# A change to a kernel

A Trainium2 kernel in Tile. Each change is traced through the code before it is run; then its result is given, and at the end why.

## The inputs

The reference program's inputs, by name, type and shape:

~~~text
x: float32 [2, 128, 64, 64]
L0_conv_ln1_w: float32 [128]
L0_conv_w_qkv: float32 [640, 128]
L0_conv_w_dw: float32 [640, 1, 3, 3]
L0_conv_temperature: float32 [4, 1, 1]
L0_conv_w_po: float32 [128, 128]
L0_conv_ln2_w: float32 [128]
L0_conv_w_proj: float32 [128, 128]
L0_conv_b_proj: float32 [128]
L1_conv_w2: float32 [128, 128, 1, 3]
L1_conv_p6w: float32 [1, 128, 7, 1]
L1_conv_w7: float32 [128, 1, 1, 5]
L1_conv_w8: float32 [128, 1, 5, 5]
L1_conv_p9w: float32 [1, 1, 7, 128]
L2_conv_kr_w: float32 [32, 32, 64, 33]
L2_conv_kr_x: float32 [32, 32, 64, 33]
L2_conv_kr_y: float32 [32, 32, 64, 33]
L2_conv_kr_z: float32 [32, 32, 64, 33]
L2_conv_ki_w: float32 [32, 32, 64, 33]
L2_conv_ki_x: float32 [32, 32, 64, 33]
L2_conv_ki_y: float32 [32, 32, 64, 33]
L2_conv_ki_z: float32 [32, 32, 64, 33]
L3_conv_wq: float32 [128, 128]
L3_conv_bq: float32 [128]
L3_conv_wk: float32 [128, 128]
L3_conv_bk: float32 [128]
L3_conv_wv: float32 [128, 128]
L3_conv_bv: float32 [128]
~~~

## The kernel

This version passes the check below. Parts that the changes do not touch are left out, as marked.

~~~python
import math
from contextlib import ExitStack, contextmanager
import numpy as np
import concourse.bass as bass
import concourse.tile as tile
from concourse import mybir
from concourse._compat import with_exitstack
F32 = mybir.dt.float32
AF = mybir.ActivationFunctionType
ALU = mybir.AluOpType
AX = mybir.AxisListType
PSUM = bass.MemoryType.PSUM
B, C, H, W = 2, 128, 64, 64
S = H * W
CH = 512
NCH = S // CH
ROWS = CH // W
NQT = S // 128
FW = W // 2 + 1
FH = H // 2 + 1
FROWS = 4
NF = FROWS * FW
def _blocks():
    f8 = np.float64
    k = {}
    k["ident"] = np.eye(128)
    k["group"] = np.kron(np.eye(32), np.full((4, 4), 0.25))
    k["center"] = np.eye(128) - 1.0 / 128
    k["mean"] = np.full((128, 128), 1.0 / 128)
    first = dict(k)
    k = {}
    ang = 2 * np.pi * np.outer(np.arange(H), np.arange(FH)) / H
# ... lines 33 to 41 stand in the diff
    inv = np.stack([np.concatenate([c, s], 1), np.concatenate([-s, c], 1)], 1).reshape(2 * FW, 2 * W)
    k["inv_w"] = inv
    k["inv_w_mirror"] = inv * np.repeat([1.0, -1.0], W)
    ang = 2 * np.pi * np.outer(np.arange(FH), np.arange(H)) / H
    k["inv_h"] = np.stack([np.cos(ang), -np.sin(ang)], 1).reshape(2 * FH, H) / (H * W)
    second = dict(k)
    k = {}
    sel = np.zeros((2, 128, 64))
# ... lines 50 to 54 left out
    k["upper"] = np.repeat([0.0, 1.0] * 4, 16).reshape(128, 1)
    k["sign"] = 1 - 2 * k["upper"]
    third = dict(k)
    return first, second, third
def _packed(blocks):
    where, at, parts = {}, 0, []
# ... lines 61 to 67 left out
_CONSTS = [_packed(b) for b in _blocks()]
def _load_consts(nc, pool, src, n):
    array, where = _CONSTS[n]
# ... lines 71 to 78 left out
    for n, _ in enumerate(main):
        if n % every == every - 1:
            next(side, None)
    for _ in side:
        pass
def _group_stats(nc, pool, psum_tile, x, cst, eps_t):
    st = pool.tile([128, NCH, 6], F32, tag="gn_st", name="gn_st")
# ... lines 86 to 135 left out
        pt = ps_pool.tile([128, 2, CH], F32, tag="sp", name="ps_maxt")
# ... lines 137 to 142 left out
def _attn_pass(nc, p_pool, ps_pool, acc_pool, blocks, q, k, values, hs, d, nh, done):
    waiting = []
    acc = [None]
    def multiply(qb, kt, p, w):
        if kt == 0 and p == 0:
            acc[0] = acc_pool.tile([128, CH], F32, tag="acc", name="ps_acc")
# ... lines 149 to 159 left out
    for qb in range(NCH):
        qm = blocks[qb % len(blocks)]
        _own_rows(nc, qm, q, slice(qb * CH, (qb + 1) * CH), hs, d + 1, nh)
        for kt in range(NQT):
            for p in range(0, nh, 2):
# ... lines 165 to 173 left out
                w = p_pool.tile([128, 2, CH], F32, tag="weights", name="weights")
                nc.scalar.activation(w, ps, AF.Exp)
                waiting.append((qb, kt, p, w))
                if len(waiting) > 1:
                    multiply(*waiting.pop(0))
                yield
    for x in waiting:
# ... lines 181 to 183 left out
def _layer0_general(ctx, tc, X, a, cst, eps5):
    nc = tc.nc
    HS, D, NH = 64, 32, 2
    one = ctx.enter_context(tc.tile_pool(name="l0_one", bufs=1))
    small = ctx.enter_context(tc.tile_pool(name="l0_small", bufs=2))
# ... lines 189 to 192 left out
    def acc():
        return accp.tile([128, CH], F32, tag="acc", name="ps_acc")
    ident = cst["ident"]
# ... lines 196 to 208 left out
    with tc.tile_pool(name="l0_w", bufs=2) as wp:
# ... lines 210 to 238 left out
        ps = acc()
# ... lines 240 to 258 left out
    for b in range(B):
        x = X[:, b, :]
        with tc.tile_pool(name="l0_xn", bufs=1) as xp, tc.tile_pool(name="l0_ch", bufs=5) as cp:
# ... lines 262 to 376 left out
        with tc.tile_pool(name="l0_p", bufs=3) as pp, tc.tile_pool(name="l0_fin", bufs=5) as cp:
            q_blocks = _zero_blocks(nc, cp, 2, NH, CH, "q_block")
            def attend(t):
                def values(kt, j):
                    return vt[:, kt, t, j : j + 2, :].rearrange("p a d -> p (a d)")
                def done(qb, ac):
# ... lines 383 to 389 left out
                    rows = slice(64 * t, 64 * t + 64)
# ... lines 391 to 403 left out
            for c in range(NCH):
# ... lines 405 to 412 left out
                pz = acc()
                nc.tensor.matmul(pz, w_pr, yn, start=True, stop=True)
                nc.vector.scalar_tensor_tensor(x[:, cols], pz, b_pr, x[:, cols], ALU.add, ALU.add)
def _skewed(first, second, n, depth=1):
    waiting = []
    for i in range(n + depth):
        if i < n:
            waiting.append((i, first(i)))
        if i >= depth:
            second(*waiting.pop(0))
ON_TILES = [(0, s) for s in (0, 1, 3, 4)] + [(1, s) for s in range(4)]
@with_exitstack
def _layer1(ctx, tc, X, a, cst, here=None, there=None):
    nc = tc.nc
    ctx.enter_context(_in_order(tc))
    one = ctx.enter_context(tc.tile_pool(name="l1_one", bufs=1))
    two = ctx.enter_context(tc.tile_pool(name="l1_two", bufs=2))
    psp = ctx.enter_context(tc.tile_pool(name="l1_ps", bufs=6, space=PSUM))
    pcp = ctx.enter_context(tc.tile_pool(name="l1_pc", bufs=2, space=PSUM))
    ident = cst["ident"]
    def bank():
        return psp.tile([128, CH], F32, tag="bank", name="ps_bank")
# ... lines 435 to 443 left out
    nc.sync.dma_start(p9.rearrange("p k c -> p (k c)"), a["L1_conv_p9w"].to_broadcast([128, 7 * C]))
    mhalf = one.tile([128, 1], F32, name="mhalf")
    nc.vector.memset(mhalf, -0.5)
    d7 = one.tile([128, C], F32, name="d7")
    dg = one.tile([128, 8, 32], F32, name="dg")
    def prepared():
        nc.vector.tensor_scalar_mul(p6, p6, -1.0 / (math.sqrt(S) * math.sqrt(7 * C)))
        nc.vector.tensor_scalar_mul(d7, ident, w7[:, 2:3])
        fold = one.tile([128, 32], F32, name="fold")
        nc.vector.tensor_reduce(fold, ident.rearrange("p (j i) -> p i j", j=4), AX.X, ALU.add)
        for t, (w, s) in enumerate(ON_TILES):
            nc.vector.tensor_scalar_mul(dg[:, t, :], fold, (w7, w8)[w][:, s : s + 1])
    GP, TW = W + 8, W + 4
# ... lines 457 to 464 stand in the diff
        g = two.tile([128, H + 8, GP], F32, name="g")
        nc.gpsimd.memset(g[:, 0:4, :], 0.0)
        nc.gpsimd.memset(g[:, H + 4 : H + 8, :], 0.0)
        nc.gpsimd.memset(g[:, 4 : H + 4, 0:4], 0.0)
        nc.gpsimd.memset(g[:, 4 : H + 4, W + 4 : W + 8], 0.0)
        for c in range(NCH):
            r = slice(c * ROWS, (c + 1) * ROWS)
            _normalized(
                nc,
                g[:, 4 + c * ROWS : 4 + (c + 1) * ROWS, 4 : W + 4],
                xi[:, r, :],
                st[:, 0:1],
                st[:, 1:2],
            )
        return g
# ... lines 480 to 540 left out
    def on_tiles(g, t2, n):
        ps = [bank() for _ in range(4)]
        for t, (w, s) in enumerate(ON_TILES):
            for c in range(4):
                h0 = n * H // 2 + c * ROWS
                for r in range(4):
                    rows, to = slice(32 * r, 32 * r + 32), slice(32 * c, 32 * c + 32)
# ... lines 548 to 566 left out
    def weights(t3, swapped):
        t9 = two.tile([128, 7, C], F32, name="t9")
        for k in range(7):
            got = t3[:, 6 - k, :] if k > 2 else swapped[:, k * C : (k + 1) * C]
# ... lines 571 to 575 left out
    def combined(t9, t2, c):
        ps = bank()
# ... lines 578 to 584 left out
            )
        return ps
    def added(b, lo, x):
        to = X[:, b, lo : lo + x.free_size()]
        nc.vector.tensor_add(to, x, to)
# ... lines 590 to 598 stand in the diff
    t9 = [weights(*x) for x in t3]
    rest = taps(1, g[1])
    steps = iter(())
    for b in range(B):
        for c in range(NCH):
            if c in (0, 2):
                z = on_tiles(g[b], t2[b], c // 2)
# ... lines 606 to 646 stand in the diff
        name="l2_aps", bufs=4, space=PSUM
    ) as aps:
        def stats(b, st):
            return _stats_steps(
                nc,
                ap,
                lambda: aps.tile([128, CH], F32, tag="pt", name="ps_stat"),
                X[:, b, :],
                cst,
                mhalf,
                st,
            )
        st = here
        if st is None:
            st = ap.tile([128, 2], F32, tag="st", name="st")
            for _ in stats(0, st):
                pass
        for b in range(B):
# ... lines 665 to 668 left out
            if b + 1 < B:
                st = ap.tile([128, 2], F32, tag="st", name="st")
                steps = stats(b + 1, st)
# ... lines 672 to 677 left out
                pt = aps.tile([128, CH], F32, tag="pt", name="ps_pt")
# ... lines 679 to 687 left out
            def transformed(i, gt):
                py = aps.tile([128, CH], F32, tag="py", name="ps_py")
                for n in range(2):
                    nc.tensor.matmul(
                        py[:, n * 4 * FH : (n + 1) * 4 * FH],
                        gt[:, n * 128 : (n + 1) * 128],
                        k["fwd_h"],
                        start=True,
                        stop=True,
                    )
                nc.vector.tensor_copy(
                    y[:, b, :, :, 4 * i : 4 * i + 4].rearrange("p f c w -> p w c f"),
                    py[:, : 8 * FH].rearrange("p (w c f) -> p w c f", w=4, c=2),
                )
            _skewed(columns, transformed, W // 4)
# ... lines 703 to 785 stand in the diff
                pt = bank()
# ... lines 787 to 793 stand in the diff
                pzt = two.tile([2 * FW, 4, 4, 32], F32, name="pzt", bufs=4)
                nc.scalar.copy(
                    pzt.rearrange("p g r o -> p r g o"),
                    pt[: 2 * FW, :].rearrange("p (r g o) -> p r g o", r=4, g=4),
                )
                got.append(pzt)
                yield
        def back(kb, direct, image):
            for b in range(B):
                pq = bank()
                for j in range(4):
                    m = 4 * kb + 1 + j
                    both = m != FH - 1
                    to = pq[:, j * 128 : (j + 1) * 128]
                    lhs = direct[b][:, j].rearrange("p r o -> p (r o)")
                    nc.tensor.matmul(to, lhs, k["inv_w"], start=True, stop=not both)
                    if both:
                        lhs = image[b][:, 3 - j].rearrange("p r o -> p (r o)")
                        nc.tensor.matmul(to, lhs, k["inv_w_mirror"], start=False, stop=True)
                m = 4 * kb + 1
                nc.vector.tensor_copy(
                    y[:, b, m : m + 4, :, :].rearrange("p m c w -> p (m c w)"), pq
                )
                yield
                if kb == BLOCKS2 - 1:
                    pq = bank()
                    lhs = image[b][:, 0].rearrange("p r o -> p (r o)")
                    nc.tensor.matmul(pq[:, :128], lhs, k["inv_w"], start=True, stop=True)
                    nc.vector.tensor_copy(
                        y[:, b, 0, :, :].rearrange("p c w -> p (c w)"), pq[:, :128]
                    )
                    yield
        def chain(*gens):
            for g in gens:
                yield from g
# ... lines 829 to 857 stand in the diff
    ) as cps:
        for b in range(B):
            xi = X[:, b, :].rearrange("p (h w) -> p h w", w=W)
            def turned_back(i):
                pt = cps.tile([128, CH], F32, tag="pt", name="ps_pt")
                for n in range(4):
                    nc.tensor.transpose(
                        pt[: 2 * FH, n * 128 : (n + 1) * 128],
                        y[:, b, :, :, 4 * i + n].rearrange("p f c -> p (f c)"),
                        ident,
                    )
                next(steps, None)
                zt = cp.tile([2 * FH, 4, 128], F32, name="zt")
                nc.scalar.copy(zt.rearrange("p i c -> p (i c)"), pt[: 2 * FH, :])
# ... lines 872 to 882 left out
            steps = iter(())
            if there is not None and b == 1:
                steps = _stats_steps(
                    nc,
                    cp,
                    lambda: cps.tile([128, CH], F32, tag="pt", name="ps_stat"),
# ... lines 889 to 895 left out
def _layer3_general(ctx, tc, X, a, cst, src, out, eps5):
# ... lines 897 to 899 left out
    one = ctx.enter_context(tc.tile_pool(name="l3_one", bufs=1))
    qkp = ctx.enter_context(tc.tile_pool(name="l3_qk", bufs=2))
    two = ctx.enter_context(tc.tile_pool(name="l3_two", bufs=2))
    pp = ctx.enter_context(tc.tile_pool(name="l3_p", bufs=3))
    spp = ctx.enter_context(tc.tile_pool(name="l3_sp", bufs=3, space=PSUM))
    accp = ctx.enter_context(tc.tile_pool(name="l3_acc", bufs=2, space=PSUM))
    ident = cst["ident"]
# ... lines 907 to 944 left out
    def all_values(g):
        vt = one.tile([128, NQT, 4, 3, 16], F32, tag="vt", name="vt")
        for kt in range(0, NQT, 4):
            ps = sp()
            for i in range(4):
                got = ps[:, i // 2, (i % 2) * 192 : (i % 2 + 1) * 192]
# ... lines 951 to 953 left out
            for i in range(4):
                got = ps[:, i // 2, (i % 2) * 192 : (i % 2 + 1) * 192]
                to = vt[:, kt + i].rearrange("p g a d -> p (g a d)")
                nc.vector.tensor_add(to, got, bv)
        return vt
    def attend(b, t, q, k, vt):
        rows = slice(64 * t, 64 * t + 64)
# ... lines 961 to 963 left out
        def done(qb, ac):
# ... lines 965 to 983 left out
    for _ in top(*qk[0]):
# ... lines 985 to 1006 left out
def _in_order(tc):
    block = tc.nc.cur_bb.bb.instructions
    start, last = len(block), {}
# ... lines 1010 to 1022 left out
def _attn_four(nc, p_pool, ps_pool, q, k, multiply):
    waiting = []
    for qb in range(NCH):
        for kt in range(NQT):
            ps = [ps_pool.tile([128, 2, CH], F32, tag="sp", name="ps_s") for _ in range(2)]
            for j in range(4):
                rows = slice(32 * j, 32 * j + 32)
# ... lines 1030 to 1036 left out
            w = p_pool.tile([128, 4, CH], F32, tag="weights", name="weights")
            for p in range(2):
                nc.scalar.activation(w[:, 2 * p : 2 * p + 2, :], ps[p], AF.Exp)
            waiting.append((qb, kt, w))
            if len(waiting) > 1:
                multiply(*waiting.pop(0))
            yield
    for x in waiting:
# ... lines 1045 to 1050 left out
        nc.gpsimd.memset(t[32 * j : 32 * j + 32, 32 * j : 32 * j + 32], 1.0)
    return t
def _power(nc, pool, out, x, least, add, exponent):
    nc.vector.tensor_scalar(out, x, least, add, ALU.max, ALU.add)
    nc.gpsimd.tensor_tensor(out, out, exponent.to_broadcast(list(out.shape)), ALU.pow)
def _stats_steps(nc, pool, psum_tile, x, cst, mhalf, got):
# ... lines 1057 to 1064 stand in the diff
    pm = psum_tile()
    nc.tensor.matmul(pm[:, 0:1], cst["group"], mv[:, 0:1], start=True, stop=True)
    mean = got[:, 0:1]
    nc.vector.tensor_copy(mean, pm[:, 0:1])
    d = pool.tile([128, 1], F32, tag="gn_d", name="gn_d")
    nc.vector.tensor_sub(d, mv[:, 0:1], mean)
    e = pool.tile([128, 1], F32, tag="gn_e", name="gn_e")
    nc.vector.scalar_tensor_tensor(e, d, d, mv[:, 1:2], ALU.mult, ALU.add)
    yield
    pv = psum_tile()
    nc.tensor.matmul(pv[:, 0:1], cst["group"], e, start=True, stop=True)
    _power(nc, pool, got[:, 1:2], pv[:, 0:1], 0.0, 1e-5, mhalf)
    yield
def _group_stats_pow(nc, pool, psum_tile, x, cst, mhalf):
    got = pool.tile([128, 2], F32, tag="gn_got", name="gn_got")
    for _ in _stats_steps(nc, pool, psum_tile, x, cst, mhalf, got):
# ... lines 1081 to 1087 stand in the diff
    cp = ctx.enter_context(tc.tile_pool(name="f0_ch", bufs=2))
    spp = ctx.enter_context(tc.tile_pool(name="f0_sp", bufs=3, space=PSUM))
    accp = ctx.enter_context(tc.tile_pool(name="f0_acc", bufs=1, space=PSUM))
    def sp():
        return spp.tile([128, 2, CH], F32, tag="sp", name="ps_sp")
    def acc(n):
        return accp.tile([128, CH], F32, tag=f"acc{n}", name=f"ps_acc{n}")
    ident = cst["ident"]
    mhalf = one.tile([128, 1], F32, name="mhalf")
    nc.vector.memset(mhalf, -0.5)
# ... lines 1098 to 1126 left out
    def spread(y):
        st = small.tile([128, 4, 6], F32, tag="ln_st", name="ln_st")
# ... lines 1129 to 1136 left out
    def scaled(y, r):
        out = cp.tile([128, 4, C], F32, tag="y", name="y")
        nc.vector.tensor_mul(out, y, r.unsqueeze(2).to_broadcast([128, 4, C]))
        return out
    def normalize(b):
# ... lines 1142 to 1146 left out
        turned, r, y = {}, {}, {}
        for c in range(NCH + 3):
# ... lines 1149 to 1153 left out
            if c < NCH:
# ... lines 1155 to 1163 left out
                turned[c] = cp.tile([128, 4, C], F32, tag="gt", name="gt", bufs=3)
# ... lines 1165 to 1173 left out
    def pointwise(pad, grp, half):
# ... lines 1175 to 1178 left out
        first, to = (0, 1) if half == 0 else (H // 2 - 1, 0)
        for r0 in range(0, H // 2 + 1, 2 * ROWS):
            n = min(2 * ROWS, H // 2 + 1 - r0)
            ps = sp() if n > 1 else acc(0).rearrange("p (o c) -> p o c", o=1)
            for i in range(0, n, ROWS):
                rows = min(ROWS, n - i)
# ... lines 1185 to 1196 left out
    def depthwise(grp, pad):
        ps = [sp() for _ in range(2)]
        for t in range(9):
            for c in range(4):
                for r in range(4):
                    rows, to = slice(32 * r, 32 * r + 32), slice(32 * c, 32 * c + 32)
# ... lines 1203 to 1211 left out
    def copy(out, in_):
        turn[0] += 1
        (nc.scalar.copy if turn[0] % 2 else nc.vector.tensor_copy)(out, in_)
# ... lines 1215 to 1224 left out
        for half in range(2):
# ... lines 1226 to 1247 left out
    def products(pool, qk, half, gram):
        tok = {}
        for r in range(5):
            if r < 4:
                ps = sp()
                for n in range(2):
                    for t in range(4):
                        nc.tensor.transpose(
                            ps[:, n, t * 128 : (t + 1) * 128],
                            qk[:, n, r, t * 128 : (t + 1) * 128],
                            ident,
                        )
                tok[r] = pool.tile([128, 2, CH], F32, tag="tok", name="tok", bufs=2)
                copy(tok[r], ps)
            if r >= 1:
                x = tok.pop(r - 1)
                for t in range(4):
                    nc.tensor.matmul(
                        gram[:, (r - 1) * 128 : r * 128],
                        x[:, 1, t * 128 : (t + 1) * 128],
                        x[:, 0, t * 128 : (t + 1) * 128],
                        start=(half == 0 and r == 1 and t == 0),
                        stop=(half == 1 and r == 4 and t == 3),
                    )
            yield
    def convolutions(pool, b, before):
        ss = small.tile([128, 2, 4], F32, tag="ss", name="ss")
        ss2 = small.tile([128, 2, 4, 2], F32, tag="ss2", name="ss2")
        gram = acc(1)
        order = [(1, 0), (1, 1), (0, 0), (0, 1), (3, 0), (4, 0), (3, 1), (4, 1)]
        frames = [frame(pool) for _ in range(2)]
        for n in range(2):
# ... lines 1280 to 1288 stand in the diff
            following = iter(())
            if n + 2 < len(order):
                frames.append(frame(pool))
                following = pointwise(frames[-1], *order[n + 2])
            if grp >= 3:
                if grp == 3:
                    qk = pool.tile([128, 2, 4, CH], F32, tag="qk2", name="qk2", bufs=1)
                for p in range(2):
                    copy(qk[:, grp - 3, 2 * p : 2 * p + 2, :], ps[p])
                run(following)
                for r in range(4):
                    squares(pool, qk[:, grp - 3, r, :], ss2[:, grp - 3, r, half : half + 1])
            else:
                out = (q1, k1)[grp]
                in_place(ps, half, out, 0)
                next(following, None)
                in_place(ps, half, out, 1)
                run(following)
                for i in range(2):
                    at = 2 * half + i
                    squares(
                        pool, out[:, at * 2 * CH : (at + 1) * 2 * CH], ss[:, grp, at : at + 1]
                    )
            if n == 0:
                for half in range(2):
                    run(pointwise(pads[half], 2, half))
                for _ in range(6):
# ... lines 1316 to 1324 stand in the diff
                run(value_tiles(0))
            elif n == 7:
                run(value_tiles(1))
                run(products(pool, qk, 1, gram))
            if n == 3:
                nq = inverse_norm(ss[:, 0, :], "nq1")
                nk = inverse_norm(ss[:, 1, :], "nk1")
                sc = small.tile([128, 1], F32, tag="sc", name="sc")
                nc.vector.scalar_tensor_tensor(sc, nq, nk, temp, ALU.mult, ALU.mult)
            if n == 4:
                for c in range(0, NCH, 2):
                    cols = slice(c * CH, (c + 2) * CH)
                    nc.vector.tensor_scalar_mul(q1[:, cols], q1[:, cols], sc)
            for _ in range((0, 0, 3, 3, 4, 4, 4, 0)[n]):
                next(taps, None)
        own = small.tile([128, 4, C], F32, tag="own", name="own", bufs=1)
# ... lines 1341 to 1349 left out
        ps = sp()
# ... lines 1351 to 1372 left out
        nc.vector.tensor_reduce(nm, lg, AX.X, ALU.max, negate=True)
# ... lines 1374 to 1384 left out
        pt = sp()
# ... lines 1386 to 1390 left out
        pt = sp()
# ... lines 1392 to 1394 left out
    def attention(pool, side):
        ac = [None, None]
        parts, pending, used = [None], [], {}
        def four(n, lhs, w, first, last):
            for j in range(4):
                rows = slice(32 * j, 32 * j + 32)
# ... lines 1401 to 1413 left out
        def multiply(qb, kt, w):
# ... lines 1415 to 1423 left out
            if i == 0:
                parts[0] = w
            else:
                t = parts[0]
                if i == 1:
                    parts[0] = pool.tile([128, 4, CH], F32, tag="sums", name="sums", bufs=2)
                nc.vector.tensor_add(
                    parts[0].rearrange("p j c -> p (j c)"),
                    t.rearrange("p j c -> p (j c)"),
                    w.rearrange("p j c -> p (j c)"),
                )
            if i == SUMMED - 1:
                pending.append((qb, kt // SUMMED, parts[0]))
        _weave(_attn_four(nc, pool, spp, q1, k1, multiply), side, 4)
# ... lines 1438 to 1443 stand in the diff
                pt = sp()[:, 0, :]
                for t in range(4):
                    nc.tensor.transpose(pt[:, t * 128 : (t + 1) * 128], y[c - 2][:, t, :], ident)
                yn[c - 2] = cp.tile([128, CH], F32, tag="gt", name="yn", bufs=3)
                nc.scalar.mul(yn[c - 2], pt, ln2)
            if c >= 3:
                pz = acc(0)
                nc.tensor.matmul(pz, w_pr, yn[c - 3], start=True, stop=True)
            if c < NCH:
                ps[c] = sp()[:, 0, :].rearrange("p (t c) -> p t c", t=4)
                for t in range(4):
# ... lines 1455 to 1468 stand in the diff
    def chain(*gens):
        for g in gens:
# ... lines 1471 to 1476 stand in the diff
        next(first)
        fold = one.tile([128, 4, 32], F32, name="fold")
        nc.vector.tensor_reduce(
            fold[:, 0, :], ident.rearrange("p (j i) -> p i j", j=4), AX.X, ALU.add
        )
        nc.vector.tensor_copy(fold[:, 1:, :], fold[:, 0:1, :].to_broadcast([128, 3, 32]))
        diag = one.tile([128, 5, 9, 32], F32, name="diag")
        wd = one.tile([128, 45], F32, name="wd")
        pw = acc(0)
        for g in range(5):
            nc.tensor.transpose(pw[:, g * 9 : g * 9 + 9], w_dw[:, g * C : (g + 1) * C], ident[:9, :9])
        nc.vector.tensor_copy(wd, pw[:, :45])
        nc.vector.tensor_mul(
            diag.rearrange("p g t i -> p (g t) i"),
            wd.unsqueeze(2).to_broadcast([128, 45, 32]),
            fold[:, 0:1, :].to_broadcast([128, 45, 32]),
        )
        nc.vector.tensor_scalar_mul(worst[:, 0:1], temp, -32.0)
        nc.vector.scalar_tensor_tensor(worst[:, 0:1], temp, 32.0, worst[:, 0:1], ALU.mult, ALU.max)
        run(first)
    before = iter(())
    for b in range(B):
        w2 = small.tile([128, 128], F32, tag="w2", name="w2")
        with tc.tile_pool(name="f0_conv", bufs=1) as pool, _in_order(tc):
            ss2, own = convolutions(pool, b, before)
        side = [channel_attention(ss2, own, w2)]
        if b + 1 < B:
            side.append(normalize(b + 1))
        with tc.tile_pool(name="f0_p", bufs=4) as pool:
            attention(pool, chain(*side))
# ... lines 1507 to 1512 stand in the diff
    SCALE = 1.0 / math.sqrt(C)
    OF_Q = [i % 16 for i in range(32)]
    OF_K = [16 + i % 16 for i in range(32)]
    ctx.enter_context(_in_order(tc))
    one = ctx.enter_context(tc.tile_pool(name="f3_one", bufs=1))
    two = ctx.enter_context(tc.tile_pool(name="f3_two", bufs=2))
    pp = ctx.enter_context(tc.tile_pool(name="f3_p", bufs=8))
    spp = ctx.enter_context(tc.tile_pool(name="f3_sp", bufs=3, space=PSUM))
    accp = ctx.enter_context(tc.tile_pool(name="f3_acc", bufs=2, space=PSUM))
    def acc():
        return accp.tile([128, CH], F32, tag="acc", name="ps_acc")
    k3 = _load_consts(nc, one, src, 2)
    upper, sign = k3["upper"], k3["sign"]
    lower = one.tile([128, 1], F32, name="lower")
    mhalf = one.tile([128, 1], F32, name="mhalf")
    nc.vector.memset(mhalf, -0.5)
# ... lines 1529 to 1546 left out
    def weights():
# ... lines 1548 to 1571 left out
        ps = acc()
# ... lines 1573 to 1580 left out
        ps = acc()
# ... lines 1582 to 1586 left out
    def queries_and_keys(b, t, f, q, k, idle):
        wqk, _, bqk, _ = f
        bq, bk, bk2 = (bqk[:, n, t : t + 1] for n in range(3))
        for c in range(NCH):
# ... lines 1591 to 1597 left out
            hi = two.tile([128, CH], F32R, tag="hi", name="hi", bufs=1)
# ... lines 1599 to 1611 left out
    def values(b, t, f, vt):
        _, wv, _, bv = f
# ... lines 1614 to 1645 left out
        ps = acc()
# ... lines 1647 to 1650 left out
    def attend(b, t, q, k, vt, early):
        ac = [None]
        def scores(qb, kt):
            ps = [spp.tile([128, 2, CH], F32, tag="sp", name="ps_s") for _ in range(2)]
            for n in range(2):
                for j in range(4):
                    rows = slice(32 * j, 32 * j + 32)
# ... lines 1658 to 1665 left out
            for p in range(2):
                w.append(pp.tile([128, 2, CH], F32, tag="weights", name="weights"))
# ... lines 1668 to 1683 left out
        def done(qb, ps):
            cols = slice(qb * CH, (qb + 1) * CH)
            places = [
# ... lines 1687 to 1702 left out
        waiting = []
        for qb in range(NCH):
            for kt in range(NQT):
                if kt % 3 == 0:
                    over = next(early, early) is early
                waiting.append((qb, kt, scores(qb, kt)))
                if len(waiting) > 2:
                    multiply(*waiting.pop(0))
                yield kt if over else None
        for x in waiting:
            multiply(*x)
    def work():
        for b in range(B):
            f = []
            yield from folded(b, f)
            for t in range(2):
                first = b == 0 and t == 0
# ... lines 1720 to 1736 left out
    side = work()
# ... lines 1738 to 1740 left out
    for _ in up_to_next(side):
        pass
    while found:
        b, t, got = found.pop()
        beside = up_to_next(side)
        for kt in attend(b, t, *got):
            if kt in (4, 12, 20):
                next(beside, None)
        for _ in beside:
            pass
def _input(nc, X, a, b):
    for i in range(4):
        cols = slice(i * (S // 4), (i + 1) * (S // 4))
        nc.sync.dma_start(X[:, b, cols], a["x"][b, :, cols])
def _inputs(tc, keep, a):
    nc = tc.nc
    X = keep.tile([128, B, S], F32, name="X")
    _input(nc, X, a, 0)
    cst = _load_consts(nc, keep, a["consts0"], 0)
    eps5 = keep.tile([128, 1], F32, name="eps5")
    nc.vector.memset(eps5, 1e-5)
# ... lines 1762 to 1788 stand in the diff
            pt = fp.tile([1, 128], F32, name="ps_most")
            nc.tensor.transpose(pt, most, cst["ident"])
            top = keep.tile([1, 1], F32, name="top")
            nc.vector.tensor_reduce(top, pt, AX.X, ALU.max)
            nc.vector.tensor_scalar(within, top, LIMIT, None, ALU.is_le)
# ... lines 1794 to 1796 left out
def _laid_out(inputs):
    get = {k: np.asarray(v) for k, v in inputs.items()}
    a = {"x": get["x"].reshape(B, C, S)}
    for k in ("ln1_w", "ln2_w", "b_proj"):
        a[f"L0_conv_{k}"] = get[f"L0_conv_{k}"]
    a["L0_conv_temperature"] = get["L0_conv_temperature"].reshape(4, 1, 1)
# ... lines 1803 to 1810 left out
    for part in "ri":
# ... lines 1812 to 1826 left out
    for i, (array, _) in enumerate(_CONSTS):
# ... lines 1828 to 1844 left out
~~~

## The check

Each version is built for the chip and then run in the instruction-level simulator with its race detector on. The run must end, and the outputs must be finite and agree with the reference within bounds. A version can fail by a data race, a semaphore race, a deadlock, NaN or inf, wrong values, a read of memory that it has not written, or a refusal by the build. The simulator fills memory that was never written with NaN and refuses most reads of bytes that still belong to an earlier tile. Tile gives a tile its slot at its first write; tiles of one tag take their slots in the order in which the code first writes them, while other ready work may be reordered; a deadlock over slots is found when the kernel is built.

## Change 1, to the kernel above

~~~diff
--- before.py
+++ after.py
@@ -33,9 +33,13 @@
     k["fwd_h"] = np.kron(np.eye(2), np.concatenate([np.cos(ang), -np.sin(ang)], 1))
     ang = 2 * np.pi * np.outer(np.arange(W), np.arange(FW)) / W
     c, s = np.cos(ang), np.sin(ang)
-    direct = np.concatenate([np.concatenate([s, c, -s], 1), np.concatenate([-c, s, c], 1)], 0)
-    image = np.concatenate([np.concatenate([s, c, -s], 1), np.concatenate([c, -s, -c], 1)], 0)
-    k["fwd_w_both"] = np.concatenate([direct, image], 1)
+    k["fwd_w_both"] = np.zeros((2, W, 2, FW + 1, 2))
+    for image, sign in enumerate((1, -1)):
+        k["fwd_w_both"][0, :, image, :FW, 0] = c
+        k["fwd_w_both"][0, :, image, :FW, 1] = -s
+        k["fwd_w_both"][1, :, image, :FW, 0] = sign * s
+        k["fwd_w_both"][1, :, image, :FW, 1] = sign * c
+    k["fwd_w_both"] = k["fwd_w_both"].reshape(2 * W, 4 * (FW + 1))
     alpha = np.full((FW, 1), 2.0)
     alpha[0] = alpha[-1] = 1.0
     c, s = alpha * c.T, alpha * s.T
@@ -457,8 +461,9 @@
     def padded(b):
         x = X[:, b, :]
         xi = x.rearrange("p (h w) -> p h w", w=W)
-        st = here
-        if b or st is None:
+        if here is not None:
+            st = here[:, b]
+        else:
             st = two.tile([128, 2], F32, tag="st", name="st")
             for _ in _stats_steps(nc, two, bank, x, cst, mhalf, st):
                 pass
@@ -590,9 +595,8 @@
     def some(gen, n):
         for _ in range(n):
             next(gen, None)
-    g = [padded(0)]
+    g = [padded(b) for b in range(B)]
     prepared()
-    g.append(padded(1))
     xt, t2 = zip(*(columns_and_convolved(x) for x in g))
     t3 = [correlated(x) for x in xt]
     some(taps(0, g[0]), 42)
@@ -606,41 +610,52 @@
                 some(rest, 4)
             ps = combined(t9[b], t2[b], c)
             some(rest, 2)
-            some(steps, 1)
+            some(steps, 2)
             added(b, c * CH, ps)
             if c in (1, 3):
                 added(b, c // 2 * S // 2, z)
         if there is not None and b == 0:
             steps = _stats_steps(nc, two, bank, X[:, 0, :], cst, mhalf, there)
 BLOCKS2 = H // 8
+PAIRS = (FW + 1) // 2
 SIGN2 = ((1, -1, -1, -1), (1, 1, 1, -1), (1, -1, 1, 1), (1, 1, -1, 1))
+def _weights_by_rows(nc, pool, a):
+    tiles = {}
+    for kb in range(BLOCKS2):
+        for mirror in (False, True):
+            lo = H - 4 - 4 * kb if mirror else 4 * kb + 1
+            for part in "ri":
+                name = f"w2_{part}{2 * kb + mirror}"
+                t = pool.tile([128, 32, NF], F32, tag=name, name=name)
+                for p in range(4):
+                    array = a[f"L2_conv_k{part}_{'wxyz'[p]}"]
+                    at, r0 = 0, lo
+                    if lo == FH - 1:
+                        nc.sync.dma_start(t[32 * p : 32 * p + 32, :, :FW], array[:, :, 0, :])
+                        at, r0 = FW, lo + 1
+                    nc.sync.dma_start(
+                        t[32 * p : 32 * p + 32, :, at:],
+                        array[:, :, r0 : lo + 4, :].rearrange("i o h w -> i o (h w)"),
+                    )
+                tiles[kb, mirror, part] = t
+    return tiles
 @with_exitstack
-def _layer2(ctx, tc, X, a, cst, src, here=None, there=None):
+def _layer2(ctx, tc, X, weights, cst, src, here=None, there=None):
     nc = tc.nc
     ctx.enter_context(_in_order(tc))
     one = ctx.enter_context(tc.tile_pool(name="l2_one", bufs=1))
     mhalf = one.tile([128, 1], F32, name="mhalf")
     nc.vector.memset(mhalf, -0.5)
-    wpool = ctx.enter_context(tc.tile_pool(name="l2_w", bufs=5))
+    wpool = ctx.enter_context(tc.tile_pool(name="l2_w", bufs=2))
     ident = cst["ident"]
     k = _load_consts(nc, one, src, 1)
-    names = "wxyz"
+    signs = one.tile([128, 1], F32, name="signs")
+    nc.vector.memset(signs, -1.0)
+    nc.vector.memset(signs[0:32, :], 1.0)
     def rows_of_weights(kb, mirror):
-        lo = H - 4 - 4 * kb if mirror else 4 * kb + 1
-        ws = []
-        for part in "ri":
-            wt = wpool.tile([128, 32, NF], F32, tag="w", name=f"w_{part}")
-            for p in range(4):
-                array = a[f"L2_conv_k{part}_{names[p]}"]
-                at, r0 = 0, lo
-                if lo == FH - 1:
-                    nc.sync.dma_start(wt[32 * p : 32 * p + 32, :, :FW], array[:, :, 0, :])
-                    at, r0 = FW, lo + 1
-                nc.sync.dma_start(
-                    wt[32 * p : 32 * p + 32, :, at:],
-                    array[:, :, r0 : lo + 4, :].rearrange("i o h w -> i o (h w)"),
-                )
-            ws.append(wt)
+        ws = wpool.tile([128, 2, 32, NF], F32, tag="w", name="w_ri")
+        for n, part in enumerate("ri"):
+            nc.sync.dma_start(ws[:, n], weights[kb, mirror, part])
         return ws
     y = one.tile([128, B, FH, 2, W], F32, name="y")
     with tc.tile_pool(name="l2_a", bufs=3) as ap, tc.tile_pool(
@@ -703,83 +718,120 @@
     two = ctx.enter_context(tc.tile_pool(name="l2_two", bufs=2))
     with tc.tile_pool(name="l2_e", bufs=3) as ep, tc.tile_pool(
         name="l2_ps", bufs=2, space=PSUM
-    ) as psp:
+    ) as psp, tc.tile_pool(name="l2_pz", bufs=1, space=PSUM) as pzp:
         def bank(tag="bank"):
             return psp.tile([128, CH], F32, tag=tag, name=f"ps_{tag}")
-        def spectra(kb, es, halves):
-            for s in halves:
-                es[s] = ep.tile([128, 4, 4, B, 3, FW], F32, tag="e", name="e")
-            todo = [4 * kb + 1 + j for j in range(4)] + [0] * (kb == BLOCKS2 - 1)
-            def transposed(m):
-                pt = bank()
-                for b in range(B):
-                    nc.tensor.transpose(
-                        pt[:, b * 128 : (b + 1) * 128],
-                        y[:, b, m, :, :].rearrange("p c w -> p (c w)"),
-                        ident,
+        def spectra(kb):
+            return [4 * kb + 1 + j for j in range(4)] + [0] * (kb == BLOCKS2 - 1)
+        def transposed(m):
+            pt = bank()
+            for b in range(B):
+                nc.tensor.transpose(
+                    pt[:, b * 128 : (b + 1) * 128],
+                    y[:, b, m, :, :].rearrange("p c w -> p (c w)"),
+                    ident,
+                )
+            yt = two.tile([128, B, 128], F32, name="yt", bufs=4)
+            nc.scalar.copy(yt.rearrange("p b i -> p (b i)"), pt[:, : B * 128])
+            return yt
+        def transformed(yt):
+            pe = bank("pe")
+            for b in range(B):
+                nc.tensor.matmul(
+                    pe[:, b * 8 * PAIRS : (b + 1) * 8 * PAIRS],
+                    yt[:, b, :],
+                    k["fwd_w_both"],
+                    start=True,
+                    stop=True,
+                )
+            return pe[:, : B * 8 * PAIRS].rearrange("p (b s f c) -> p b s f c", b=B, s=2, c=2)
+        def placed(kb, m, got, image, e, scalar):
+            if image:
+                if m == FH - 1:
+                    return
+                s, row = (1, 4 * kb + 4 - m) if m else (0, 0)
+            else:
+                if not m:
+                    return
+                s, row = 0, m - 4 * kb - 1
+            def copied(r, p, n=1):
+                to = slice(32 * p, 32 * p + 32 * n)
+                of = slice(32 * (r ^ p), 32 * (r ^ p) + 32 * n)
+                sign = signs if n == 4 else float(SIGN2[r][p])
+                out = e[to, row, :, 4 * r : 4 * r + 4].rearrange("p f (b c) -> p b f c", c=2)
+                sign = sign[to, :] if n == 4 else sign
+                if scalar:
+                    nc.scalar.mul(out, got[of, :, s], sign)
+                else:
+                    nc.vector.tensor_scalar_mul(out, got[of, :, s], sign)
+            copied(0, 0, 4)
+            copied(2, 2, 2)
+            copied(2, 0)
+            copied(2, 1)
+            yield
+            for r in (1, 3):
+                for p in range(4):
+                    copied(r, p)
+                yield
+        def together(*gens):
+            gens = list(gens)
+            while gens:
+                for g in list(gens):
+                    if next(g, gens) is gens:
+                        gens.remove(g)
+                yield
+        def rows_in(kb, rows, places, es, yts=None):
+            if yts is None:
+                yts = [transposed(m) for m in rows]
+                yield
+            gots = [transformed(yt) for yt in yts]
+            yield
+            yield from copies(kb, rows, gots, places, es)
+        def copies(kb, rows, gots, places, es):
+            for image in places:
+                if es[image] is None:
+                    es[image] = ep.tile([128, 4, 2 * PAIRS, 8 * B], F32, tag="e", name="e")
+                yield from together(
+                    *(
+                        placed(kb, m, got, image, es[image], i % 2 == 0)
+                        for i, (m, got) in enumerate(zip(rows, gots))
                     )
-                yt = two.tile([128, B, 128], F32, name="yt")
-                nc.scalar.copy(yt.rearrange("p b i -> p (b i)"), pt[:, : B * 128])
-                return yt
-            def transformed(m, yt):
-                places = []
-                if m and 0 in halves:
-                    places.append((0, es[0], m - 4 * kb - 1))
-                if 1 in halves and m != FH - 1:
-                    places.append((1, es[1], 4 * kb + 4 - m) if m else (0, es[1], 0))
-                if not places:
-                    return
-                pe = bank("pe")
-                for b in range(B):
+                )
+        def products(ws, e, pz):
+            z = two.tile([128, PAIRS, 2, 4, 16], F32, name="z", bufs=1)
+            zf = z.rearrange("p j n a x -> p (j n a x)")
+            for j in range(PAIRS):
+                last = j == PAIRS - 1
+                if j % 4 == 0:
+                    ph = bank() if last else pzp.tile([128, CH], F32, tag=f"z{j}", name="ps_z")
+                for s in range(4):
+                    fw = s * FW + 2 * j
+                    if last:
+                        w = ws[:, :, :, fw : fw + 1].to_broadcast([128, 2, 32, 2])
+                    else:
+                        w = ws[:, :, :, fw : fw + 2]
+                    out = ph[32 * s : 32 * s + 32, j % 4 * 128 : j % 4 * 128 + 128]
                     nc.tensor.matmul(
-                        pe[:, b * 6 * FW : (b + 1) * 6 * FW],
-                        yt[:, b, :],
-                        fwd_w,
+                        out.rearrange("p (n f o) -> p n f o", n=2, f=2),
+                        e[:, s, 2 * j : 2 * j + 2, :].rearrange("p f x -> p (f x)"),
+                        w.rearrange("p n o f -> p n f o"),
                         start=True,
                         stop=True,
                     )
-                got = pe[:, : B * 6 * FW].rearrange("p (b s e f) -> p b s e f", b=B, s=2, e=3)
-                for r in range(4):
-                    for p in range(4):
-                        to, of = slice(32 * p, 32 * p + 32), slice(32 * (r ^ p), 32 * (r ^ p) + 32)
-                        for s, e, row in places:
-                            out, x = e[to, row, r], got[of, :, s]
-                            if p % 2:
-                                nc.vector.tensor_scalar_mul(out, x, float(SIGN2[r][p]))
-                            else:
-                                nc.scalar.mul(out, x, float(SIGN2[r][p]))
-                    yield
-            waiting = []
-            for i in range(len(todo) + 1):
-                if i < len(todo):
-                    waiting.append((todo[i], transposed(todo[i])))
-                    yield
-                if i:
-                    yield from transformed(*waiting.pop(0))
-        half = FW // 2 + 1
-        def products(ws, e, got):
-            ph = [bank(f"freq{n}") for n in range(2)]
-            for fw in range(FW):
-                for n in range(2):
-                    for s in range(4):
-                        out = ph[fw // half][
-                            32 * s : 32 * s + 32, (fw % half) * 16 : (fw % half + 1) * 16
-                        ]
-                        nc.tensor.matmul(
-                            out.rearrange("p (x c) -> p x c", c=2),
-                            ws[n][:, :, s * FW + fw],
-                            e[:, s, :, :, 1 - n : 3 - n, fw].rearrange("p r b e -> p (r b) e"),
-                            start=(n == 0),
-                            stop=(n == 1),
-                        )
+                if j % 4 == 3 or last:
+                    lo, n = j // 4 * CH, (j % 4 + 1) * 128
+                    nc.vector.transpose(zf[:, lo : lo + n], ph[:, :n])
                 yield
-            pz = two.tile([128, 4 * B, FW, 2], F32, name="pz")
-            for n, (lo, hi) in enumerate(((0, half), (half, FW))):
-                (nc.vector.tensor_copy if n else nc.scalar.copy)(
-                    pz[:, :, lo:hi, :].rearrange("p x f c -> p f x c"),
-                    ph[n][:, : (hi - lo) * 16].rearrange("p (f x c) -> p f x c", x=4 * B, c=2),
-                )
-            got.append(pz)
+            for c in range(2):
+                parts = [
+                    z[:, :, n, 0::3, (c + n) % 2 :: 2]
+                    for n in range(2)
+                ]
+                nc.vector.tensor_tensor(
+                    pz[:, :, :, c].rearrange("p x (j f) -> p j f x", f=2),
+                    *parts,
+                    ALU.add if c else ALU.subtract,
+                )
             yield
         def turned(pz, got):
             for b in range(B):
@@ -787,7 +839,7 @@
                 for r in range(4):
                     nc.tensor.transpose(
                         pt[: 2 * FW, r * 128 : (r + 1) * 128],
-                        pz[:, r * B + b, :, :].rearrange("p f c -> p (f c)"),
+                        pz[:, r * B + b, :FW, :].rearrange("p f c -> p (f c)"),
                         ident,
                     )
                 yield
@@ -829,29 +881,52 @@
         def alongside(main, side, steps):
             done = 0
             for n, _ in enumerate(main):
-                while done < steps * (n + 1) / (FW + 1):
+                while done < steps * (n + 1) / PAIRS:
                     next(side, None)
                     done += 1
             for _ in side:
                 pass
-        fwd_w = k["fwd_w_both"]
+        pzs = [
+            two.tile([128, 4 * B, 2 * PAIRS, 2], F32, name=f"pz{n}", bufs=1) for n in range(2)
+        ]
         es = [None, None]
-        for _ in spectra(0, es, (0,)):
-            pass
+        first = spectra(0)
+        for i in (0, 2):
+            for _ in rows_in(0, first[i : i + 2], (0,), es):
+                pass
         before = None
         for kb in range(BLOCKS2):
-            direct, image, pz, after = [], [], [], []
+            direct, image = [], []
             e, es = es, [None, None]
-            side = spectra(0, e, (1,))
+            nxt = spectra(kb + 1) if kb + 1 < BLOCKS2 else []
+            gots = []
+            def begun():
+                yts = [transposed(m) for m in nxt[:2]]
+                yield
+                gots.extend(transformed(yt) for yt in yts)
+                yield
+                yield from copies(kb + 1, nxt[:2], gots, (1,), es)
+            def ended():
+                yts = [transposed(m) for m in nxt[2:]]
+                yield from copies(kb + 1, nxt[:2], gots, (0,), es)
+                yield from turned(pzs[0], direct)
+                yield from rows_in(kb + 1, nxt[2:4], (0, 1), es, yts[:2])
+                if nxt[4:]:
+                    yield from rows_in(kb + 1, nxt[4:], (0, 1), es, yts[2:])
             if before:
-                side = chain(turned(before[2][1], before[1]), back(kb - 1, before[0], before[1]))
-            alongside(products(rows_of_weights(kb, False), e[0], pz), side, 8 if before else 20)
-            side = turned(pz[0], direct)
-            if kb + 1 < BLOCKS2:
-                side = chain(side, spectra(kb + 1, es, (0, 1)))
-            alongside(products(rows_of_weights(kb, True), e[1], pz), side, 24)
-            before = (direct, image, pz)
-        for _ in chain(turned(before[2][1], before[1]), back(BLOCKS2 - 1, before[0], before[1])):
+                side, n = [turned(pzs[1], before[1]), back(kb - 1, *before)], 7
+            else:
+                side, n = [rows_in(0, first[i : i + 2], (1,), e) for i in (0, 2)], 10
+            if nxt:
+                side.append(begun())
+                n += 5
+            alongside(products(rows_of_weights(kb, False), e[0], pzs[0]), chain(*side), n)
+            side, n = turned(pzs[0], direct), 4
+            if nxt:
+                side, n = ended(), 14
+            alongside(products(rows_of_weights(kb, True), e[1], pzs[1]), side, n)
+            before = (direct, image)
+        for _ in chain(turned(pzs[1], before[1]), back(BLOCKS2 - 1, *before)):
             pass
     with tc.tile_pool(name="l2_c", bufs=3) as cp, tc.tile_pool(
         name="l2_cps", bufs=4, space=PSUM
@@ -1057,8 +1132,7 @@
     st = pool.tile([128, NCH, 6], F32, tag="gn_st", name="gn_st")
     for c in range(NCH):
         nc.vector.bn_stats(st[:, c, :], x[:, c * CH : (c + 1) * CH])
-        if c % 2:
-            yield
+        yield
     mv = pool.tile([128, 2], F32, tag="gn_mv", name="gn_mv")
     nc.vector.bn_aggr(mv, st)
     yield
@@ -1081,7 +1155,7 @@
         pass
     return got[:, 0:1], got[:, 1:2]
 @with_exitstack
-def _layer0(ctx, tc, X, a, cst, worst, there):
+def _layer0(ctx, tc, X, a, cst, worst, there, dram):
     nc = tc.nc
     one = ctx.enter_context(tc.tile_pool(name="f0_one", bufs=1))
     small = ctx.enter_context(tc.tile_pool(name="f0_small", bufs=2))
@@ -1280,9 +1354,6 @@
             run(pointwise(frames[n], *order[n]))
         pads = [frame(pool, "vpad") for _ in range(2)]
         taps = value_taps(pads)
-        later = iter(())
-        if b == 1:
-            later = _stats_steps(nc, small, lambda: acc(0), X[:, 0, :], cst, mhalf, there)
         qk = None
         for n, (grp, half) in enumerate(order):
             ps = depthwise(grp, frames.pop(0))
@@ -1316,9 +1387,6 @@
                     next(before, None)
             elif n == 1:
                 run(before)
-            if n in (3, 4):
-                for _ in range(4):
-                    next(later, None)
             if n == 5:
                 run(products(pool, qk, 0, gram))
             elif n == 6:
@@ -1438,6 +1506,12 @@
         sums()
     def finish(b, w2):
         x = X[:, b, :]
+        stats = []
+        if b == B - 1:
+            stats = [
+                _stats_steps(nc, small, lambda: acc(1), X[:, i, :], cst, mhalf, there[:, i])
+                for i in range(B)
+            ]
         ps, r, y, yn = {}, {}, {}, {}
         for c in range(NCH + 3):
             if 2 <= c < NCH + 2:
@@ -1455,14 +1529,19 @@
                     tok = slice(c * CH + t * 128, c * CH + (t + 1) * 128)
                     nc.tensor.matmul(ps[c][:, t, :], q1[:, tok], w_po, start=True, stop=False)
                     nc.tensor.matmul(ps[c][:, t, :], v[:, tok], w2, start=False, stop=True)
+            if 1 <= c < NCH + 1:
+                y[c - 1] = scaled(ps[c - 1], r[c - 1])
             if c < NCH:
                 r[c] = spread(ps[c])
-            if 1 <= c < NCH + 1:
-                y[c - 1] = scaled(ps[c - 1], r[c - 1])
             if c >= 3:
                 cols = slice((c - 3) * CH, (c - 2) * CH)
                 nc.vector.scalar_tensor_tensor(x[:, cols], pz, b_pr, x[:, cols], ALU.add, ALU.add)
+                for i in stats:
+                    next(i)
             yield
+        for _ in range(4):
+            for i in stats:
+                next(i, None)
     def run(gen):
         for _ in gen:
             pass
@@ -1471,6 +1550,7 @@
             yield from g
     for b in range(1, B):
         _input(nc, X, a, b)
+    rows_of_weights = _weights_by_rows(nc, dram, a)
     with _in_order(tc):
         first = normalize(0)
         next(first)
@@ -1507,6 +1587,7 @@
         before = finish(b, w2)
     with _in_order(tc):
         run(before)
+    return rows_of_weights
 @with_exitstack
 def _layer3(ctx, tc, X, a, cst, src, out, worst, here):
     nc = tc.nc
@@ -1762,27 +1843,29 @@
     return X, cst, eps5
 @with_exitstack
 def _general(ctx, tc, a, out):
+    dram = ctx.enter_context(tc.tile_pool(name="g_dram", bufs=1, space=bass.MemoryType.DRAM))
     keep = ctx.enter_context(tc.tile_pool(name="g_keep", bufs=1))
     X, cst, eps5 = _inputs(tc, keep, a)
     for b in range(1, B):
         _input(tc.nc, X, a, b)
     _layer0_general(tc, X, a, cst, eps5)
     _layer1(tc, X, a, cst)
-    _layer2(tc, X, a, cst, a["consts1"])
+    _layer2(tc, X, _weights_by_rows(tc.nc, dram, a), cst, a["consts1"])
     _layer3_general(tc, X, a, cst, a["consts2"], out, eps5)
 @with_exitstack
 def kernel_body(ctx, tc, a, out):
     nc = tc.nc
     flagp = ctx.enter_context(tc.tile_pool(name="flag", bufs=1))
     within = flagp.tile([1, 1], mybir.dt.int32, name="within")
+    dram = ctx.enter_context(tc.tile_pool(name="dram", bufs=1, space=bass.MemoryType.DRAM))
     with tc.tile_pool(name="keep", bufs=1) as keep:
         X, cst, eps5 = _inputs(tc, keep, a)
         worst = keep.tile([128, 1 + 2 * B], F32, name="worst")
-        st = keep.tile([128, 3, 2], F32, name="st")
-        _layer0(tc, X, a, cst, worst, st[:, 0])
-        _layer1(tc, X, a, cst, st[:, 0], st[:, 1])
-        _layer2(tc, X, a, cst, a["consts1"], st[:, 1], st[:, 2])
-        _layer3(tc, X, a, cst, a["consts2"], out, worst, st[:, 2])
+        st = keep.tile([128, B + 2, 2], F32, name="st")
+        rows_of_weights = _layer0(tc, X, a, cst, worst, st[:, :B], dram)
+        _layer1(tc, X, a, cst, st[:, :B], st[:, B])
+        _layer2(tc, X, rows_of_weights, cst, a["consts1"], st[:, B], st[:, B + 1])
+        _layer3(tc, X, a, cst, a["consts2"], out, worst, st[:, B + 1])
         with tc.tile_pool(name="flag_ps", bufs=1, space=PSUM) as fp:
             most = keep.tile([128, 1], F32, name="most")
             nc.vector.tensor_reduce(most, worst, AX.X, ALU.max)
~~~

### Trace

1. The hunks in order.
- `fwd_w_both`: now [128, 136] with a zero pad column, was [128, 198].
- `padded`: takes `here[:, b]`; both images are padded before `prepared()`.
- Layer 1: `some(steps, 2)`.
- `_weights_by_rows`: 32 DRAM tiles [128, 32, 132], written by sync DMAs.
- `_layer2` head: pool `l2_w` goes to 2 slots of [128, 2, 32, 132]; new `signs`.
- `l2_ps` keeps tags bank and pe (2 each), with new `l2_pz` tags z0, z4, z8, z12. `e` is [128, 4, 34, 16], plus new `z` and two fixed `pz`. `products`, `placed` and the kb loop are new.
- `turned` reads `:FW`.
- `_stats_steps` yields on every chunk.
- Layer 0: statistics move to `finish` on `acc(1)`; `scaled` goes before `spread`.
- `kernel_body`, `_general`: a DRAM pool; `st` has B+2 = 4 rows.

2. Transform matrix. Input a+ib times exp(-iθ) gives real ac+bs and imaginary -as+bc. The code puts c, -s for the real rows and `sign * s`, `sign * c` for the imaginary rows. With sign -1 this is the transform of the conjugate. The old blocks 1 and 2 were (c; s), (-s; c) and (c; -s), (-s; -c), the same four. Width is 2·34·2 = 136, and `8 * PAIRS` with PAIRS = 17 is 136. Two images fill 272 of 512 columns of a bank. Pad column 33 is a written zero.

3. Statistics count. A generator yields 8 + 3 = 11 times. In layer 1 `some(steps, 2)` over 8 chunks of b=1 gives 16 calls, enough. In `turned_back` one `next(steps, None)` per tile over W//4 = 16 would also cover 11; the loop driving it and the layer 2 front consumer are left out, so their counts cannot be closed here.

4. Layer 0 statistics. With b == 1, c=3 updates x chunk 0 and then both generators read chunk 0. At c=10 chunk 7 is updated, then read. Could one read before its update? No: `next(i)` follows the `scalar_tensor_tensor` on the same columns, and image 0 was finished in the earlier `finish`. Eight calls take the chunks, and four more take aggregate, mean, variance and end. Two generators hold two `gn_st` and two `gn_mv` in `small` with bufs=2. `acc(1)` has one slot, but each `pm` is written and copied inside one step, and for `pv` the vector half of `_power` reads it in the same step. The call `next(i)` without a default occurs only 8 times against 11 yields, so no StopIteration.

5. `scaled` before `spread`. At c, `r[c-1]` comes from the previous trip. Live sp tiles are `ps[c-1]`, pt and `ps[c]`, three for three slots, and `ps[c-1]` is now released earlier. Closed.

6. Layer 1 rows. `st[:, :B]` is [128, 2, 2], so `here[:, b]` is [128, 2], written by `finish` as `there[:, i]`. Row B is written by layer 1 and read by layer 2; row B+1 by layer 2 and read by layer 3. With `here` None, two `st` tiles of two slots are used, and `mhalf` is set before. Closed.

7. DRAM weights. For kb=7 mirror, lo = 32 = FH-1: row 0 fills columns 0..32 and rows 33..35 fill 33..131. For kb=0 mirror, lo = 60, rows 60..63. All 128 rows by 132 columns are written by four p. A load `ws[:, n] <- weights[kb, mirror, part]` reads a Tile DRAM tile, so the semaphore wait is tracked; the Trainium skill's DMA page says a dependent DMA needs the first one's completion, and the tile dependency gives it. Each write has 1024 runs, far below 65,535 descriptors. PSUM is untouched.

8. PSUM total. `l2_ps` 2 tags × 2 = 4 banks, `l2_pz` 4 × 1 = 4 banks, 8 in all; `l2_aps` is scoped by its own with, and `l2_cps` opens after. SBUF shrinks: weights 84,480 to 67,584 bytes, e 38,016 to 26,112; z adds 8,704 and yt 2,048.

9. `placed`. r=0, n=4 reads all quadrants in place with `signs` 1, -1, -1, -1, which equals SIGN2[0]. `copied(2, 2, 2)` writes 64..127 from 0..63 with +1, matching SIGN2[2][2] and [2][3] and r^p = 0, 1. (2,0) and (2,1) are single. Rows r=1,3 go one by one. So all x = 4r+2b+c are written for every partition, including f=33. Do ScalarE and VectorE share a pe bank? The engine follows i, and each `got` has one i in both places, so each bank has one reader engine.

10. `products`, j=0: stationary `e[:, s, 0:2, :]` is [128, 32], moving is (n, f, o) = 128 columns, output 32 partitions at 32s, 128 columns. j=3 fills columns 384..511. j=16 uses `bank()`, width 128, lo = 2048, and zf has 2176 columns. The final w column 32 is broadcast; its false partner multiplies e column 33, which is zero. Every matmul is start and stop alone, so clearing of `has_written` harms nothing.

11. Transpose. The skill's VectorE page gives independent 32×32 blocks. Block (j, n, f') holds (f, x) by o; after it, partition 32s+o has (f, x). Thus z axis a = 2f'+f, and `0::3` picks f'=f. c=0 gives wr·re - wi·im; c=1 gives wr·im + wi·re. The x step of 2 leaves r·2+b, the index `r * B + b` of `turned`. PSUM is the only input and output is SBUF. The later adds have two SBUF inputs, both starting at partition 0, so no quadrant split. Patterns have three free dimensions.

12. Slots over kb. kb=0: e[0] is filled; the side fills e[1]; `begun` opens es[1], three of three. In the mirror half es[0] takes the slot of e[0], whose last matmul is already traced. The next `begun` takes the slot of e[1]. The two pe tiles opened in `begun` live until `copies(..., (0,), es)` in `ended`, and nothing between opens a pe. Then `rows_in(nxt[2:4])` opens two, and `nxt[4:]` one. yt peaks at three of four. The j=16 bank is filled and transposed in one step, while at most one `turned` or `back` holds another.

13. Last trips. For kb+1=7, rows are 29..32 and 0. Image rows are 3, 2, 1 from 29..31, row 0 from m=0; direct rows 0..3 from 29..32. `y` rows written by `back(kb - 1)` are older than those read. Is pzs[1] overwritten before `turned`? `alongside` drains its side in the direct half, and the mirror half writes pzs[1] later. pzs[0] is read in the mirror half and rewritten in the next direct half. pzt's four slots are freed by `back` before `ended` opens more. Closures see the current kb since each side is drained in its trip.

14. Weighing. No fault is found in the printed lines. Riskiest is the new `z` route through `nc.vector.transpose`; it closes with `0::3` and `(c + n) % 2 :: 2`. What remains is the omitted consumer counts of `steps` and the decorator handing back the return value of `_layer0`. The forecast is a pass.

Verdict before the run: it passes the check (chance of passing: 82 in 100).

### Result

The version passed the check. It also gave the right result on a Trainium2 chip.

## Why change 1 passed

A near version read memory that it had not written, or went out of bounds:

~~~text
RuntimeError: Attempt to read data for sbuf tensor st_74 (id: 11) accessed memory that's uninitialized
~~~

From that version to this one:

~~~diff
--- before.py
+++ after.py
@@ -611,5 +611,5 @@
             ps = combined(t9[b], t2[b], c)
             some(rest, 2)
-            some(steps, 1)
+            some(steps, 2)
             added(b, c * CH, ps)
             if c in (1, 3):
~~~

The weak point is the number of calls that drive a side generator. `_stats_steps` used to yield on odd chunks only: 4 + 3 = 7 yields. The changed line yields after every `bn_stats`: 8 + 3 = 11. In `_layer1` the generator for image 0 is made after b=0, so only the eight chunks of b=1 drive it.

With `some(steps, 1)` that is 8 calls, and the eighth stops after the last `bn_stats`. `nc.vector.tensor_copy(mean, pm[:, 0:1])` needs the tenth call and `_power(nc, pool, got[:, 1:2], ...)` the eleventh. Neither would be traced, so `st[:, B]` would stay unwritten.

`some(steps, 2)` gives 16 calls, so both columns are written before `_layer2` takes `st[:, B]` as `here`. The near version differs in this line alone, and its message reports an uninitialized read of `st_74`, likely the `st` tile of `keep`.

The old kernel was protected by 7 yields against 8 calls. `finish` is safe too: 8 calls plus 4 give 12 per generator. The rule comes from the code: a generator's body runs only as far as it is called. The message shows the unwritten read.

The trace in hindsight. The forecast was right. Step 3 decided it: 11 yields against 16 calls, the very line in which the near version differs. It did not say that one call per chunk would stop at 8, and step 14 ranked the `z` route as riskiest instead. Step 3 left the consumers of `steps` in layer 2 open because their lines are left out; step 14 also left open the return value of `_layer0`. The pass settles both for the simulator, and the right result on the chip supports them there.

To carry over. When yields are added to a generator that is advanced a fixed number of times and never drained, count yields against calls at every consumer, and find which call performs the write that later code reads.
